# A four-stage graph attention network with feed-forward layers and multi-head attention

A Trainium2 kernel in raw Bass, and a series of changes to it. Each change is traced through the code, then its result is given.

The kernel works through the batch in pairs, slot 0 and slot 1, with separate buffers such as `X`, `X1`, `R`, `T` and `PT` for each slot. One list, `order`, names the stages of both slots, and every compute engine walks that list in the same order, so that one slot's matmuls run beside the other slot's softmax and layer norm. Each slot alternates between two PSUM banks in `work`, ordered by the counts `filled` and `evacuated`, and accumulates in `acc`, ordered by `acc_filled` and `acc_evacuated`. Before the loop `dve` folds the attention vectors into extra columns of `w0_sb` and `wg_sb`. `sp` loads `x` and stores `X[s]` to `out`, and the `sent` semaphores tell `dve` when `X[s]` may be overwritten.

## The inputs

The reference program's inputs, by name, type and shape:

~~~text
x: float32 [16, 512, 256]
adj: int32 [16, 512, 512]
L0_gnn_w: float32 [256, 256]
L0_gnn_a1: float32 [256, 1]
L0_gnn_a2: float32 [256, 1]
L1_gnn_attn_w: float32 [3, 512]
L1_gnn_attn_b: float32 [3]
L1_gnn_W1: float32 [3, 256, 1024]
L1_gnn_b1: float32 [3, 1024]
L1_gnn_W2: float32 [3, 1024, 256]
L1_gnn_b2: float32 [3, 256]
L1_gnn_g1: float32 [3, 256]
L1_gnn_beta1: float32 [3, 256]
L1_gnn_g2: float32 [3, 256]
L1_gnn_beta2: float32 [3, 256]
L2_gnn_W: float32 [256, 256]
L2_gnn_a: float32 [512, 1]
L3_gnn_Wq: float32 [256, 256]
L3_gnn_Wk: float32 [256, 256]
L3_gnn_Wv: float32 [256, 256]
L3_gnn_Wo: float32 [256, 256]
~~~

## The kernel

This version passes the check below.

~~~python
from contextlib import ExitStack
import concourse.bass as bass
from concourse import mybir
F32 = mybir.dt.float32
BF16 = mybir.dt.bfloat16
I32 = mybir.dt.int32
ALU = mybir.AluOpType
ACT = mybir.ActivationFunctionType
P = 128
MASKED = -1e30
LOWEST = -3e38
EPS = 1e-5
TOPK = 16
ALPHA = {"L0": 0.1, "L1.0": 0.2, "L1.1": 0.2, "L1.2": 0.2, "L2": 0.2}
SLOTS = 2
class Events:
    def __init__(self, sems, events, first=0):
        self.sems, self.first, self.base, total = sems, first, {}, 0
        for key, count in events:
            self.base[key] = total
            total += count
        self.per_batch = total
    def index(self, key, n=0):
        return self.base[key] + n
    def value(self, it, key, n=0):
        return it * self.per_batch + (self.first + self.base[key] + n + 1)
def build(nc, x, adj, w0, a01, a02, attn_w, attn_b, w1, b1, w2, b2, g1, beta1, g2, beta2,
          w2g, a2g, wq, wk, wv, wo, out):
    B, N, D = x.shape
    L, _, F = w1.shape
    NT = N // P
    DC = D // P
    FC = F // P
    NH = 8
    DK = D // NH
    HPC = P // DK
    DA = D + 2
    PAIRS = B // SLOTS
    L1K = [f"L1.{l}" for l in range(L)]
    ATT = ["L0"] + L1K + ["L2"]
    HEADS = [f"head{h}" for h in range(NH)]
    order = []
    def add(slot, key, *stages):
        order.extend((slot, stage, key) for stage in stages)
    A, Bs = 0, 1
    add(A, "L0", "masks", "xT", "hid", "bc")
    add(Bs, "L0", "masks", "xT", "hid", "bc")
    add(A, "L0", "pT", "agg")
    add(Bs, "L0", "pT", "agg")
    add(A, "L1.0", "xT", "s", "bc")
    add(A, "L1.0", "pT", "agg")
    def weave(f, fk, a, ak):
        mid = "s" if ak in L1K else "hid"
        add(f, fk, "hT", "ffn1a")
        add(a, ak, "xT")
        add(f, fk, "ffn1b")
        add(a, ak, mid, "bc")
        add(f, fk, "ffn2a")
        add(a, ak, "pT", "agg")
        add(f, fk, "ffn2b")
    for l in range(L):
        weave(A, L1K[l], Bs, L1K[l])
        weave(Bs, L1K[l], A, (L1K + ["L2"])[l + 1])
    add(A, "L3", "xT", "qkv")
    add(Bs, "L2", "xT", "hid", "bc")
    add(A, HEADS[0], "scores")
    add(Bs, "L2", "pT", "agg")
    add(A, HEADS[0], "pT", "pv")
    add(Bs, "L3", "xT", "qkv")
    for h in range(1, NH):
        add(A, HEADS[h], "scores")
        if h > 1:
            add(Bs, HEADS[h - 2], "pT", "pv")
        add(Bs, HEADS[h - 1], "scores")
        add(A, HEADS[h], "pT", "pv")
    add(Bs, HEADS[NH - 2], "pT", "pv")
    add(Bs, HEADS[NH - 1], "scores")
    add(A, "L3", "norm", "proj")
    add(Bs, HEADS[NH - 1], "pT", "pv")
    add(Bs, "L3", "norm", "proj")
    with ExitStack() as ctx:
        def sb(name, shape, dt=F32):
            return ctx.enter_context(nc.sbuf_tensor(name, shape, dt))
        def pair(name, shape, dt=F32):
            return [sb(f"{name}_{s}", shape, dt) for s in range(SLOTS)]
        def sem(name):
            return ctx.enter_context(nc.semaphore(name))
        def signal(name, events, first=0):
            return Events([sem(f"{name}_{s}") for s in range(SLOTS)], events, first)
        ident = sb("ident", [P, P])
        no_diag = sb("no_diag", [P, P], BF16)
        minus_half = sb("minus_half", [P, NT])
        w0_sb = sb("w0_sb", [P, DC, DA])
        wg_sb = sb("wg_sb", [P, DC, DA])
        aw_sb = sb("aw_sb", [P, L, DC, 2])
        ab_sb = sb("ab_sb", [P, L, NT, 2])
        w1_sb = sb("w1_sb", [P, L, DC, F])
        b1_sb = sb("b1_sb", [P, L, FC])
        w2_sb = sb("w2_sb", [P, L, FC, D])
        g1t_sb = sb("g1t_sb", [P, L, DC])
        beta1t_sb = sb("beta1t_sb", [P, L, DC])
        g1_sb = sb("g1_sb", [P, L, D])
        c1_sb = sb("c1_sb", [P, L, D])
        g2_sb = sb("g2_sb", [P, L, D])
        beta2_sb = sb("beta2_sb", [P, L, D])
        wq_sb = sb("wq_sb", [P, DC, D])
        wk_sb = sb("wk_sb", [P, DC, D])
        wv_sb = sb("wv_sb", [P, DC, D])
        wo_sb = sb("wo_sb", [P, DC, D])
        gT = sb("gT", [P, FC, N])
        HX = pair("HX", [P, NT, D])
        X = pair("X", [P, NT, D])
        X1 = pair("X1", [P, NT, D])
        R = pair("R", [P, NT, D])
        XT = pair("XT", [P, DC, N])
        V = pair("V", [P, NT, DA])
        T = pair("T", [P, NT, N])
        PT = pair("PT", [P, NT, N])
        neg0 = pair("neg0", [P, NT, N], BF16)
        neg1 = pair("neg1", [P, NT, N], BF16)
        s12 = pair("s12", [P, NT, 2])
        row_max = pair("row_max", [P, NT])
        neg_z = pair("neg_z", [P, NT])
        alpha_target = pair("alpha_target", [P, NT])
        neg_max = pair("neg_max", [P, NT])
        den = pair("den", [P, NT])
        rden = pair("rden", [P, NT])
        top = pair("top", [P, NT, TOPK])
        stats = pair("stats", [P, NT, 6])
        mean_var = pair("mean_var", [P, NT, 2])
        var_eps = pair("var_eps", [P, NT])
        rstd = pair("rstd", [P, NT])
        has_edge = pair("has_edge", [P, NT])
        edge_nan = pair("edge_nan", [P, NT])
        den3 = pair("den3", [P, NT, NH])
        rden3 = pair("rden3", [P, NT, NH])
        QT = [R[s][:].rearrange("p a b -> p (a b)").rearrange("p (c n) -> p c n", c=DC) for s in range(SLOTS)]
        KT = [X[s][:].rearrange("p a b -> p (a b)").rearrange("p (c n) -> p c n", c=DC) for s in range(SLOTS)]
        work = [[ctx.enter_context(nc.psum_tensor(f"work_{s}_{i}", [P, N], F32)) for i in range(2)]
                for s in range(SLOTS)]
        acc = [[ctx.enter_context(nc.psum_tensor(f"acc_{s}_{i}", [P, 2, D], F32)) for i in range(NT // 2)]
               for s in range(SLOTS)]
        loaded = sem("loaded")
        consts = sem("consts")
        folded = sem("folded")
        held = sem("held")
        x_in = signal("x_in", [("L0", 16)])
        adj_in = signal("adj_in", [("L0", 16)])
        sent = signal("sent", [("L3", 16)], first=16)
        masked = signal("masked", [("L0", 3)])
        uses = []
        for k in ATT:
            uses += [(f"xT {k}", DC), (f"s {k}", 1) if k in L1K else (f"v {k}", NT), (f"bc {k}", 1), (f"pT {k}", NT)]
            if k in L1K:
                uses += [(f"hT {k}", DC), (f"g {k}", FC)]
        uses += [("xT L3", DC), ("q L3", DC), ("k L3", DC), ("v L3", NT)]
        for k in HEADS:
            uses += [(f"scores {k}", NT), (f"pT {k}", NT)]
        uses += [("oT L3", DC)]
        turn = Events(None, uses)
        assert turn.per_batch % 2 == 0
        per_bank = turn.per_batch // 2
        filled = [[sem(f"filled_{s}_{i}") for i in range(2)] for s in range(SLOTS)]
        evacuated = [[sem(f"evacuated_{s}_{i}") for i in range(2)] for s in range(SLOTS)]
        acc_uses = [("L0", 1)] + [(k + c, 1) for k in L1K for c in ("", " ffn")] + [("L2", 1), ("heads", 1), ("L3", 1)]
        acc_filled = signal("acc_filled", acc_uses)
        acc_evacuated = signal("acc_evacuated", acc_uses, first=1)
        neg_z_ready = signal("neg_z_ready", [(k, 1) for k in ATT])
        neg_max_ready = signal("neg_max_ready", [(k, 1) for k in ATT + HEADS])
        edge_step = signal("edge_step", [("L0", 3)])
        topk_step = signal("topk_step", [("L2", 3 * NT)])
        alpha_target_ready = signal("alpha_target_ready", [(k, 1) for k in ATT])
        alpha_z_done = signal("alpha_z_done", [(k, NT) for k in ATT])
        lrelu_done = signal("lrelu_done", [(k, NT) for k in ATT])
        exp_done = signal("exp_done", [(k, NT) for k in ATT + HEADS])
        kept = signal("kept", [("L2", NT)])
        rden_ready = signal("rden_ready", [(k, 1) for k in ATT + ["L3"]])
        elu_step = signal("elu_step", [("L0", 2), ("L2", 2)])
        sum_ready = signal("sum_ready", [(k, 1) for k in ("L0", "L1", "L2")])
        norms = [(k, 1) for k in ["L0"] + [q + c for q in L1K for c in (" h", " x")] + ["L1", "L2", "L3"]]
        stats_ready = signal("stats_ready", norms)
        mean_ready = signal("mean_ready", norms)
        var_ready = signal("var_ready", norms)
        rstd_ready = signal("rstd_ready", norms)
        normed = signal("normed", norms)
        affine_half = signal("affine_half", [(k + c, 1) for k in L1K for c in (" h", " x")])
        affine_done = signal("affine_done", [(k + c, 1) for k in L1K for c in (" h", " x")])
        def wait(eng, sig, s, it, key, n=0):
            eng.wait_ge(sig.sems[s], sig.value(it, key, n))
        def hold(dve):
            dve.sem_inc(held, 1)
        def bank_of(key, n=0):
            i = turn.index(key, n)
            return i % 2, i // 2
        def fill(pe, s, it, key, n=0):
            b, k = bank_of(key, n)
            pe.wait_ge(evacuated[s][b], it * per_bank + (k + 1))
            return work[s][b], filled[s][b]
        def evacuate(eng, s, it, key, n=0):
            b, k = bank_of(key, n)
            eng.wait_ge(filled[s][b], it * per_bank + (k + 1))
            return work[s][b], evacuated[s][b]
        def wait_evacuated(eng, s, it, key, n=0):
            b, k = bank_of(key, n)
            eng.wait_ge(evacuated[s][b], it * per_bank + (k + 2))
        def target_score(s, key, t):
            return s12[s][:, t, 0:1] if key in L1K else V[s][:, t, D:D + 1]
        SOURCE = {"L0": HX, "L1.0": X1, "L1.1": X, "L1.2": X, "L2": X1, "L3": X1}
        def wait_source(eng, s, it, key):
            if key == "L0":
                wait(eng, x_in, s, it, "L0", 15)
            elif key in ("L1.1", "L1.2"):
                wait(eng, affine_done, s, it, L1K[L1K.index(key) - 1] + " x")
            else:
                wait(eng, normed, s, it, {"L1.0": "L0", "L2": "L1", "L3": "L2"}[key])
        def walk(it, stages):
            for s, stage, key in order:
                if stage in stages:
                    stages[stage](s, it, key)
        N_LOADS = 6 + L * (2 * DC + 5 + 5) + 4
        N_CONSTS = 5
        N_FOLDED = 4 * DC + 2 * L + 1
        block = ctx.enter_context(nc.Block())
        @block.sync
        def _(sp):
            n_loads = [0]
            def load(dst, src):
                sp.dma_start(dst, src).then_inc(loaded, 16)
                n_loads[0] += 1
            def load_columns(dst, src):
                sp.dma_start(dst, src.rearrange("(c p) -> p c", p=P), allow_slow_non_contiguous=True)\
                    .then_inc(loaded, 16)
                n_loads[0] += 1
            def load_x(s, it):
                sp.dma_start(HX[s][:], x[it * SLOTS + s].rearrange("(t p) d -> p t d", p=P)).then_inc(x_in.sems[s], 16)
            def row(src):
                return src.rearrange("(o d) one -> o (d one)", o=1)
            for s in range(SLOTS):
                sp.sem_inc(sent.sems[s], 16)
            load_x(0, 0)
            load(w0_sb[:, :, 0:D], w0.rearrange("(c p) n -> p c n", p=P))
            load(gT[:, 0, 0:D], row(a01).broadcast_to([P, D]))
            load(gT[:, 1, 0:D], row(a02).broadcast_to([P, D]))
            load(gT[:, 2, 0:2 * D], row(a2g).broadcast_to([P, 2 * D]))
            load(gT[:, 3, 0:L], attn_b.rearrange("(o l) -> o l", o=1).broadcast_to([P, L]))
            load(wg_sb[:, :, 0:D], w2g.rearrange("(c p) n -> p c n", p=P))
            load_x(1, 0)
            for l in range(L):
                for half in range(2):
                    for c in range(DC):
                        load(aw_sb[:, l, c, half:half + 1],
                             attn_w[l, half * D + c * P:half * D + (c + 1) * P].rearrange("(p one) -> p one", one=1))
                load(w1_sb[:, l], w1[l].rearrange("(c p) f -> p c f", p=P))
                load(w2_sb[:, l], w2[l].rearrange("(c p) n -> p c n", p=P))
                load_columns(b1_sb[:, l], b1[l])
                load_columns(g1t_sb[:, l], g1[l])
                load_columns(beta1t_sb[:, l], beta1[l])
                for dst, src in ((g1_sb[:, l], g1), (c1_sb[:, l], beta1), (gT[:, 4 + l, 0:D], b2),
                                 (g2_sb[:, l], g2), (beta2_sb[:, l], beta2)):
                    load(dst, src[l:l + 1, :].broadcast_to([P, D]))
            for dst, src in ((wq_sb, wq), (wk_sb, wk), (wv_sb, wv), (wo_sb, wo)):
                load(dst[:], src.rearrange("(c p) n -> p c n", p=P))
            assert n_loads[0] == N_LOADS
            def store(s, it):
                wait(sp, normed, s, it, "L3")
                sp.dma_start(out[it * SLOTS + s].rearrange("(t p) d -> p t d", p=P), X[s][:]).then_inc(sent.sems[s], 16)
            with sp.Fori(0, PAIRS - 1) as it:
                for s in range(SLOTS):
                    wait(sp, normed, s, it, "L1")
                    load_x(s, it + 1)
                for s in range(SLOTS):
                    store(s, it)
            for s in range(SLOTS):
                store(s, PAIRS - 1)
            for s in range(SLOTS):
                wait(sp, sent, s, PAIRS - 1, "L3", 15)
        @block.gpsimd
        def _(pool):
            def load_adj(s, it):
                pool.dma_start(neg1[s][:], adj[it * SLOTS + s].rearrange("(t p) j -> p t j", p=P))\
                    .then_inc(adj_in.sems[s], 16)
            for s in range(SLOTS):
                load_adj(s, 0)
            pool.memset(ident[:], 0.0).then_inc(consts, 1)
            pool.memset(no_diag[:], 1.0).then_inc(consts, 1)
            pool.memset(minus_half[:], -0.5).then_inc(consts, 1)
            pool.wait_ge(consts, 3)
            for m, fill_with in ((ident, 1.0), (no_diag, 0.0)):
                pool.affine_select(out=m[:], in_=m[:], compare_op=ALU.not_equal, fill=fill_with, base=0,
                                   pattern=[[-1, P]], channel_multiplier=1).then_inc(consts, 1)
            pool.wait_ge(consts, N_CONSTS)
            pool.wait_ge(folded, N_FOLDED)
            def rsqrt(s, it, key):
                wait(pool, var_ready, s, it, key)
                pool.tensor_tensor(rstd[s][:], var_eps[s][:], minus_half[:], ALU.pow).then_inc(rstd_ready.sems[s], 1)
            def affine(s, it, key, dst, src, gain, shift):
                l = L1K.index(key[:4])
                wait(pool, normed, s, it, key)
                pool.tensor_tensor(dst[:], src[:], gain[:, l:l + 1, :].broadcast_to([P, NT, D]), ALU.mult)\
                    .then_inc(affine_half.sems[s], 1)
                wait(pool, affine_half, s, it, key)
                pool.tensor_tensor(dst[:], dst[:], shift[:, l:l + 1, :].broadcast_to([P, NT, D]), ALU.add)\
                    .then_inc(affine_done.sems[s], 1)
            def agg(s, it, key):
                if key in L1K:
                    rsqrt(s, it, key + " h")
                    affine(s, it, key + " h", R[s], HX[s], g1_sb, c1_sb)
                else:
                    rsqrt(s, it, key)
            def ffn2b(prefetch):
                def stage(s, it, key):
                    rsqrt(s, it, key + " x")
                    affine(s, it, key + " x", X[s], X[s], g2_sb, beta2_sb)
                    if key == L1K[-1]:
                        rsqrt(s, it, "L1")
                        if prefetch:
                            load_adj(s, it + 1)
                return stage
            with pool.Fori(0, PAIRS - 1) as it:
                walk(it, {"agg": agg, "ffn2b": ffn2b(True), "proj": rsqrt})
            walk(PAIRS - 1, {"agg": agg, "ffn2b": ffn2b(False), "proj": rsqrt})
        @block.vector
        def _(dve):
            dve.wait_ge(loaded, 16 * N_LOADS)
            for c in range(DC):
                for half in range(2):
                    dve.tensor_tensor_reduce(X1[half][:, c, :], w0_sb[:, c, 0:D], gT[:, half, 0:D], 1.0, 0.0,
                                             ALU.mult, ALU.add, w0_sb[:, c, D + half:D + half + 1]).then_inc(folded, 1)
                    dve.tensor_tensor_reduce(X1[half][:, DC + c, :], wg_sb[:, c, 0:D], gT[:, 2, half * D:(half + 1) * D],
                                             1.0, 0.0, ALU.mult, ALU.add,
                                             wg_sb[:, c, D + half:D + half + 1]).then_inc(folded, 1)
            for l in range(L):
                dve.tensor_tensor(c1_sb[:, l], c1_sb[:, l], gT[:, 4 + l, 0:D], ALU.add).then_inc(folded, 1)
            dve.memset(ab_sb[:], 0.0).then_inc(folded, 1)
            dve.wait_ge(folded, 4 * DC + L + 1)
            for l in range(L):
                dve.tensor_copy(ab_sb[:, l, :, 0], gT[:, 3, l:l + 1].broadcast_to([P, NT])).then_inc(folded, 1)
            dve.wait_ge(folded, N_FOLDED)
            dve.wait_ge(consts, N_CONSTS)
            for s in range(SLOTS):
                dve.memset(den[s][:], 0.0).then_inc(evacuated[s][0], 1)
                dve.memset(rden[s][:], 0.0).then_inc(evacuated[s][1], 1)
                dve.memset(neg_z[s][:], 0.0).then_inc(acc_evacuated.sems[s], 1)
            def make_masks(s, it, key):
                wait(dve, adj_in, s, it, "L0", 15)
                dve.tensor_scalar(neg0[s][:], neg1[s][:], 0.0, MASKED, ALU.is_equal, ALU.mult).then_inc(masked.sems[s], 1)
                wait(dve, masked, s, it, "L0", 0)
                dve.tensor_copy(neg1[s][:], neg0[s][:]).then_inc(masked.sems[s], 1)
                wait(dve, masked, s, it, "L0", 1)
                for t in range(NT):
                    last = dve.tensor_tensor(neg1[s][:, t, t * P:(t + 1) * P], neg0[s][:, t, t * P:(t + 1) * P],
                                             no_diag[:], ALU.mult)
                last.then_inc(masked.sems[s], 1)
                wait(dve, masked, s, it, "L0", 2)
            def x_transposed(s, it, key):
                bank, done = evacuate(dve, s, it, f"xT {key}", 1)
                dve.tensor_copy(XT[s][:, 1, :], bank[:]).then_inc(done, 1)
            def scores_of_x(s, it, key):
                bank, done = evacuate(dve, s, it, f"s {key}")
                dve.tensor_tensor(s12[s][:], bank[:, 0:NT * 2].rearrange("p (t k) -> p t k", k=2),
                                  ab_sb[:, L1K.index(key)], ALU.add).then_inc(done, 1)
            def masked_max(s, it, key):
                bank, done = evacuate(dve, s, it, f"bc {key}")
                neg = neg1 if key in L1K else neg0
                hold(dve)
                for t in range(NT):
                    last = dve.tensor_tensor_reduce(T[s][:, t, :], bank[:], neg[s][:, t, :], 1.0, LOWEST,
                                                    ALU.add, ALU.max, row_max[s][:, t:t + 1])
                last.then_inc(done, 1)
                wait_evacuated(dve, s, it, f"bc {key}")
                target = s12[s][:, :, 0] if key in L1K else V[s][:, :, D]
                dve.scalar_tensor_tensor(neg_z[s][:], row_max[s][:], -1.0, target, ALU.mult, ALU.subtract)\
                    .then_inc(neg_z_ready.sems[s], 1)
                if key == "L0":
                    dve.tensor_scalar(has_edge[s][:], row_max[s][:], 0.5 * MASKED, None, ALU.is_gt)\
                        .then_inc(edge_step.sems[s], 1)
                    wait(dve, edge_step, s, it, "L0", 0)
                    dve.reciprocal(edge_nan[s][:], has_edge[s][:]).then_inc(edge_step.sems[s], 1)
                    wait(dve, edge_step, s, it, "L0", 1)
                    dve.tensor_tensor(edge_nan[s][:], edge_nan[s][:], has_edge[s][:], ALU.mult)\
                        .then_inc(edge_step.sems[s], 1)
                if key == "L2":
                    for t in range(NT):
                        dve.max(top[s][:, t, 0:8], T[s][:, t, :]).then_inc(topk_step.sems[s], 1)
                    for t in range(NT):
                        wait(dve, topk_step, s, it, "L2", t)
                        hold(dve)
                        dve.match_replace(PT[s][:, t, :], top[s][:, t, 0:8], T[s][:, t, :], LOWEST)\
                            .then_inc(topk_step.sems[s], 1)
                    for t in range(NT):
                        wait(dve, topk_step, s, it, "L2", NT + t)
                        hold(dve)
                        dve.max(top[s][:, t, 8:16], PT[s][:, t, :]).then_inc(topk_step.sems[s], 1)
                    wait(dve, topk_step, s, it, "L2", 3 * NT - 1)
                dve.tensor_scalar(alpha_target[s][:], target, ALPHA[key], None, ALU.mult)\
                    .then_inc(alpha_target_ready.sems[s], 1)
                wait(dve, neg_z_ready, s, it, key)
                dve.scalar_tensor_tensor(neg_max[s][:], neg_z[s][:], ALPHA[key], neg_z[s][:], ALU.mult, ALU.min)\
                    .then_inc(neg_max_ready.sems[s], 1)
                for t in range(NT):
                    wait(dve, alpha_z_done, s, it, key, t)
                    dve.scalar_tensor_tensor(PT[s][:, t, :], T[s][:, t, :], target_score(s, key, t), PT[s][:, t, :],
                                             ALU.add, ALU.max).then_inc(lrelu_done.sems[s], 1)
            def weights_transposed(s, it, key):
                if key == "L2":
                    for t in range(NT):
                        wait(dve, exp_done, s, it, key, t)
                        dve.scalar_tensor_tensor(T[s][:, t, :], T[s][:, t, :], top[s][:, t, TOPK - 1:TOPK],
                                                 PT[s][:, t, :], ALU.is_ge, ALU.mult).then_inc(kept.sems[s], 1)
                if key in ATT:
                    wait(dve, exp_done, s, it, key, NT - 1)
                    dve.reciprocal(rden[s][:], den[s][:]).then_inc(rden_ready.sems[s], 1)
                for j in range(1, NT, 2):
                    bank, done = evacuate(dve, s, it, f"pT {key}", j)
                    dve.tensor_copy(PT[s][:, j, :], bank[:]).then_inc(done, 1)
            def layer_norm(s, it, key, dst):
                for t in range(NT):
                    last = dve.bn_stats(stats[s][:, t, :], R[s][:, t, :])
                last.then_inc(stats_ready.sems[s], 1)
                wait(dve, stats_ready, s, it, key)
                hold(dve)
                for t in range(NT):
                    last = dve.bn_aggr(mean_var[s][:, t, :], stats[s][:, t, :])
                last.then_inc(mean_ready.sems[s], 1)
                wait(dve, mean_ready, s, it, key)
                dve.tensor_scalar(var_eps[s][:], mean_var[s][:, :, 1], EPS, None, ALU.add).then_inc(var_ready.sems[s], 1)
                wait(dve, rstd_ready, s, it, key)
                for t in range(NT):
                    last = dve.tensor_scalar(dst[:, t, :], R[s][:, t, :], mean_var[s][:, t, 0:1], rstd[s][:, t:t + 1],
                                             ALU.subtract, ALU.mult)
                last.then_inc(normed.sems[s], 1)
            def agg(s, it, key):
                if key in L1K:
                    wait_source(dve, s, it, key)
                    wait(dve, rden_ready, s, it, key)
                    wait(dve, acc_filled, s, it, key)
                    for t in range(NT):
                        last = dve.scalar_tensor_tensor(R[s][:, t, :], acc[s][t // 2][:, t % 2, :], rden[s][:, t:t + 1],
                                                        SOURCE[key][s][:, t, :], ALU.mult, ALU.add)
                    last.then_inc(acc_evacuated.sems[s], 1)
                    wait(dve, acc_evacuated, s, it, key)
                    layer_norm(s, it, key + " h", HX[s])
                else:
                    E = T[s][:, :, 0:D]
                    wait(dve, acc_evacuated, s, it, key)
                    dve.tensor_scalar(E, E, 1.0, -1.0, ALU.min, ALU.add).then_inc(elu_step.sems[s], 1)
                    wait(dve, elu_step, s, it, key, 0)
                    dve.tensor_tensor(R[s][:], R[s][:], E, ALU.max).then_inc(elu_step.sems[s], 1)
                    wait(dve, elu_step, s, it, key, 1)
                    dve.tensor_tensor(R[s][:], R[s][:], SOURCE[key][s][:], ALU.add).then_inc(sum_ready.sems[s], 1)
                    wait(dve, sum_ready, s, it, key)
                    layer_norm(s, it, key, X1[s])
            def h_transposed(s, it, key):
                l = L1K.index(key)
                bank, done = evacuate(dve, s, it, f"hT {key}", 1)
                dve.tensor_scalar(XT[s][:, 1, :], bank[:], g1t_sb[:, l, 1:2], beta1t_sb[:, l, 1:2], ALU.mult, ALU.add)\
                    .then_inc(done, 1)
            def after_ffn(s, it, key):
                wait(dve, affine_done, s, it, key + " h")
                wait(dve, acc_filled, s, it, key + " ffn")
                for i in range(NT // 2):
                    last = dve.tensor_tensor(R[s][:, 2 * i:2 * i + 2, :], acc[s][i][:], R[s][:, 2 * i:2 * i + 2, :],
                                             ALU.add)
                last.then_inc(acc_evacuated.sems[s], 1)
                wait(dve, acc_evacuated, s, it, key + " ffn")
                if key == L1K[0]:
                    dve.wait_ge(sent.sems[s], it * 16 + 16)
                layer_norm(s, it, key + " x", X[s])
                if key == L1K[-1]:
                    wait(dve, affine_done, s, it, key + " x")
                    dve.tensor_tensor(R[s][:], X[s][:], X1[s][:], ALU.add).then_inc(sum_ready.sems[s], 1)
                    wait(dve, sum_ready, s, it, "L1")
                    layer_norm(s, it, "L1", X1[s])
            def qkv(s, it, key):
                for c in range(DC):
                    bank, done = evacuate(dve, s, it, "k L3", c)
                    dve.tensor_copy(KT[s][:, c, :], bank[:]).then_inc(done, 1)
            def head_scores(s, it, key):
                for t in range(NT):
                    bank, done = evacuate(dve, s, it, f"scores {key}", t)
                    hold(dve)
                    dve.tensor_tensor_reduce(T[s][:, t, :], bank[:], neg0[s][:, t, :], 1.0, LOWEST, ALU.add, ALU.max,
                                             row_max[s][:, t:t + 1]).then_inc(done, 1)
                wait_evacuated(dve, s, it, f"scores {key}", NT - 2)
                wait_evacuated(dve, s, it, f"scores {key}", NT - 1)
                dve.tensor_scalar(neg_max[s][:], row_max[s][:], -1.0, None, ALU.mult).then_inc(neg_max_ready.sems[s], 1)
            def head_outputs(s, it, key):
                wait(dve, exp_done, s, it, HEADS[-1], NT - 1)
                dve.reciprocal(rden3[s][:], den3[s][:]).then_inc(rden_ready.sems[s], 1)
                wait(dve, rden_ready, s, it, "L3")
                wait(dve, acc_filled, s, it, "heads")
                for i in range(NT // 2):
                    per_head = rden3[s][:, 2 * i:2 * i + 2, :].rearrange("p t (h o) -> p (t h) o", o=1)
                    last = dve.tensor_tensor(
                        R[s][:, 2 * i:2 * i + 2, :].rearrange("p t (h k) -> p (t h) k", k=DK),
                        acc[s][i][:].rearrange("p t (h k) -> p (t h) k", k=DK),
                        per_head.broadcast_to([P, 2 * NH, DK]), ALU.mult)
                last.then_inc(acc_evacuated.sems[s], 1)
                bank, done = evacuate(dve, s, it, "oT L3", 1)
                dve.tensor_scalar(XT[s][:, 1, :], bank[:], 0.0, None, ALU.max).then_inc(done, 1)
            def after_proj(s, it, key):
                wait(dve, acc_filled, s, it, "L3")
                for t in range(NT):
                    last = dve.scalar_tensor_tensor(R[s][:, t, :], X1[s][:, t, :], edge_nan[s][:, t:t + 1],
                                                    acc[s][t // 2][:, t % 2, :], ALU.mult, ALU.add)
                last.then_inc(acc_evacuated.sems[s], 1)
                wait(dve, acc_evacuated, s, it, "L3")
                layer_norm(s, it, "L3", X[s])
            with dve.Fori(0, PAIRS) as it:
                walk(it, {"masks": make_masks, "xT": x_transposed, "s": scores_of_x, "bc": masked_max,
                          "pT": weights_transposed, "agg": agg, "hT": h_transposed, "ffn2b": after_ffn, "qkv": qkv,
                          "scores": head_scores, "norm": head_outputs, "proj": after_proj})
        @block.scalar
        def _(act):
            act.wait_ge(loaded, 16 * N_LOADS)
            act.wait_ge(folded, N_FOLDED)
            def x_transposed(s, it, key):
                bank, done = evacuate(act, s, it, f"xT {key}", 0)
                act.activation(XT[s][:, 0, :], bank[:], ACT.Copy).then_inc(done, 1)
            def projected(s, it, key):
                for t in range(NT):
                    bank, done = evacuate(act, s, it, f"v {key}", t)
                    act.activation(V[s][:, t, :], bank[:, 0:DA], ACT.Copy).then_inc(done, 1)
            def softmax(s, it, key):
                wait(act, alpha_target_ready, s, it, key)
                for t in range(NT):
                    act.activation(PT[s][:, t, :], T[s][:, t, :], ACT.Identity, bias=alpha_target[s][:, t:t + 1],
                                   scale=ALPHA[key]).then_inc(alpha_z_done.sems[s], 1)
                dst = PT if key == "L2" else T
                for t in range(NT):
                    wait(act, lrelu_done, s, it, key, t)
                    act.activation(dst[s][:, t, :], PT[s][:, t, :], ACT.Exp, bias=neg_max[s][:, t:t + 1],
                                   accum_out=den[s][:, t:t + 1]).then_inc(exp_done.sems[s], 1)
            def weights_transposed(s, it, key):
                for j in range(0, NT, 2):
                    bank, done = evacuate(act, s, it, f"pT {key}", j)
                    act.activation(PT[s][:, j, :], bank[:], ACT.Copy).then_inc(done, 1)
            def agg(s, it, key):
                if key in L1K:
                    return
                wait(act, rden_ready, s, it, key)
                wait(act, acc_filled, s, it, key)
                for t in range(NT):
                    act.activation(R[s][:, t, :], acc[s][t // 2][:, t % 2, :], ACT.Copy, scale=rden[s][:, t:t + 1])
                for t in range(NT):
                    last = act.activation(T[s][:, t, 0:D], acc[s][t // 2][:, t % 2, :], ACT.Exp,
                                          scale=rden[s][:, t:t + 1])
                last.then_inc(acc_evacuated.sems[s], 1)
            def h_transposed(s, it, key):
                l = L1K.index(key)
                bank, done = evacuate(act, s, it, f"hT {key}", 0)
                act.activation(XT[s][:, 0, :], bank[:], ACT.Identity, scale=g1t_sb[:, l, 0:1],
                               bias=beta1t_sb[:, l, 0:1]).then_inc(done, 1)
            def gelu(part):
                def stage(s, it, key):
                    l = L1K.index(key)
                    for f in part:
                        bank, done = evacuate(act, s, it, f"g {key}", f)
                        act.activation(gT[:, f, :], bank[:], ACT.Gelu, bias=b1_sb[:, l, f:f + 1]).then_inc(done, 1)
                return stage
            def qkv(s, it, key):
                for c in range(DC):
                    bank, done = evacuate(act, s, it, "q L3", c)
                    act.activation(QT[s][:, c, :], bank[:], ACT.Copy, scale=float(DK) ** -0.5).then_inc(done, 1)
                for t in range(NT):
                    bank, done = evacuate(act, s, it, "v L3", t)
                    act.activation(V[s][:, t, 0:D], bank[:, 0:D], ACT.Copy).then_inc(done, 1)
            def head_exp(s, it, key):
                wait(act, neg_max_ready, s, it, key)
                h = HEADS.index(key)
                for t in range(NT):
                    act.activation(T[s][:, t, :], T[s][:, t, :], ACT.Exp, bias=neg_max[s][:, t:t + 1],
                                   accum_out=den3[s][:, t, h:h + 1]).then_inc(exp_done.sems[s], 1)
            def outputs_transposed(s, it, key):
                bank, done = evacuate(act, s, it, "oT L3", 0)
                act.activation(XT[s][:, 0, :], bank[:], ACT.Relu).then_inc(done, 1)
            with act.Fori(0, PAIRS) as it:
                walk(it, {"xT": x_transposed, "hid": projected, "bc": softmax, "pT": weights_transposed, "agg": agg,
                          "hT": h_transposed, "ffn1a": gelu(range(FC // 2)), "ffn1b": gelu(range(FC // 2, FC)),
                          "qkv": qkv, "scores": head_exp, "norm": outputs_transposed})
        @block.tensor
        def _(pe):
            pe.wait_ge(loaded, 16 * N_LOADS)
            pe.wait_ge(consts, N_CONSTS)
            pe.wait_ge(folded, N_FOLDED)
            def transpose_tiles(s, it, key, n, src, c):
                bank, done = fill(pe, s, it, key, n)
                for t in range(NT):
                    last = pe.transpose(bank[:, t * P:(t + 1) * P], src[:, t, c * P:(c + 1) * P], ident[:])
                last.then_inc(done, 1)
            def acc_fill(s, it, key):
                pe.wait_ge(acc_evacuated.sems[s], acc_evacuated.value(it, key) - 1)
            def wait_xT(s, it, key):
                for c in range(DC):
                    wait_evacuated(pe, s, it, key, c)
            def xT(s, it, key):
                wait_source(pe, s, it, key)
                for c in range(DC):
                    transpose_tiles(s, it, f"xT {key}", c, SOURCE[key][s], c)
            def project(s, it, key, weights, columns):
                for t in range(NT):
                    bank, done = fill(pe, s, it, key, t)
                    for c in range(DC):
                        last = pe.matmul(bank[:, 0:columns], XT[s][:, c, t * P:(t + 1) * P], weights[:, c, 0:columns],
                                         start=(c == 0), stop=(c == DC - 1))
                    last.then_inc(done, 1)
            def hid(s, it, key):
                wait_xT(s, it, f"xT {key}")
                project(s, it, f"v {key}", w0_sb if key == "L0" else wg_sb, DA)
            def scores_of_x(s, it, key):
                wait_xT(s, it, f"xT {key}")
                bank, done = fill(pe, s, it, f"s {key}")
                for t in range(NT):
                    for c in range(DC):
                        last = pe.matmul(bank[:, 2 * t:2 * t + 2], XT[s][:, c, t * P:(t + 1) * P],
                                         aw_sb[:, L1K.index(key), c, :], start=(c == 0), stop=(c == DC - 1))
                last.then_inc(done, 1)
            def broadcast(s, it, key):
                if key in L1K:
                    wait_evacuated(pe, s, it, f"s {key}")
                else:
                    for t in range(NT - 2, NT):
                        wait_evacuated(pe, s, it, f"v {key}", t)
                bank, done = fill(pe, s, it, f"bc {key}")
                for t in range(NT):
                    col = s12[s][:, t, 1:2] if key in L1K else V[s][:, t, D + 1:D + 2]
                    last = pe.transpose(bank[:, t * P:(t + 1) * P], col.broadcast_to([P, P]), ident[:])
                last.then_inc(done, 1)
            def weights_transposed(s, it, key):
                wait(pe, kept if key == "L2" else exp_done, s, it, key, NT - 1)
                for j in range(NT):
                    transpose_tiles(s, it, f"pT {key}", j, T[s], j)
            def agg(s, it, key):
                acc_fill(s, it, key)
                src = SOURCE[key] if key in L1K else V
                for j in range(NT):
                    wait_evacuated(pe, s, it, f"pT {key}", j)
                    for t in range(NT):
                        last = pe.matmul(acc[s][t // 2][:, t % 2, :], PT[s][:, j, t * P:(t + 1) * P], src[s][:, j, 0:D],
                                         start=(j == 0 and t % 2 == 0), stop=(j == NT - 1), skip_group_check=True)
                last.then_inc(acc_filled.sems[s], 1)
            def h_transposed(s, it, key):
                wait(pe, normed, s, it, key + " h")
                for c in range(DC):
                    transpose_tiles(s, it, f"hT {key}", c, HX[s], c)
            def ffn1(part):
                def stage(s, it, key):
                    l = L1K.index(key)
                    wait_xT(s, it, f"hT {key}")
                    for f in part:
                        bank, done = fill(pe, s, it, f"g {key}", f)
                        for c in range(DC):
                            last = pe.matmul(bank[:], w1_sb[:, l, c, f * P:(f + 1) * P], XT[s][:, c, :],
                                             start=(c == 0), stop=(c == DC - 1))
                        last.then_inc(done, 1)
                return stage
            def ffn2(part):
                def stage(s, it, key):
                    l = L1K.index(key)
                    if part[0] == 0:
                        acc_fill(s, it, key + " ffn")
                    for f in part:
                        wait_evacuated(pe, s, it, f"g {key}", f)
                        for t in range(NT):
                            last = pe.matmul(acc[s][t // 2][:, t % 2, :], gT[:, f, t * P:(t + 1) * P], w2_sb[:, l, f, :],
                                             start=(f == 0 and t % 2 == 0), stop=(f == FC - 1), skip_group_check=True)
                    if part[-1] == FC - 1:
                        last.then_inc(acc_filled.sems[s], 1)
                return stage
            def qkv(s, it, key):
                wait_xT(s, it, "xT L3")
                for name, weights in (("q L3", wq_sb), ("k L3", wk_sb)):
                    for m in range(DC):
                        bank, done = fill(pe, s, it, name, m)
                        for c in range(DC):
                            last = pe.matmul(bank[:], weights[:, c, m * P:(m + 1) * P], XT[s][:, c, :],
                                             start=(c == 0), stop=(c == DC - 1))
                        last.then_inc(done, 1)
                project(s, it, "v L3", wv_sb, D)
            def head_scores(s, it, key):
                h = HEADS.index(key)
                m, r = h // HPC, h % HPC * DK
                for t in range(NT):
                    bank, done = fill(pe, s, it, f"scores {key}", t)
                    pe.matmul(bank[:], QT[s][r:r + DK, m, t * P:(t + 1) * P], KT[s][r:r + DK, m, :],
                              start=True, stop=True).then_inc(done, 1)
            def head_output(s, it, key):
                h = HEADS.index(key)
                if h == 0:
                    acc_fill(s, it, "heads")
                for j in range(NT):
                    wait_evacuated(pe, s, it, f"pT {key}", j)
                    for t in range(NT):
                        last = pe.matmul(acc[s][t // 2][:, t % 2, h * DK:(h + 1) * DK], PT[s][:, j, t * P:(t + 1) * P],
                                         V[s][:, j, h * DK:(h + 1) * DK], start=(j == 0 and t % 2 == 0),
                                         stop=(j == NT - 1), skip_group_check=True)
                if h == NH - 1:
                    last.then_inc(acc_filled.sems[s], 1)
            def outputs_transposed(s, it, key):
                wait(pe, acc_evacuated, s, it, "heads")
                for c in range(DC):
                    transpose_tiles(s, it, "oT L3", c, R[s], c)
            def proj(s, it, key):
                wait_xT(s, it, "oT L3")
                acc_fill(s, it, "L3")
                for t in range(NT):
                    for c in range(DC):
                        last = pe.matmul(acc[s][t // 2][:, t % 2, :], XT[s][:, c, t * P:(t + 1) * P], wo_sb[:, c, :],
                                         start=(c == 0 and t % 2 == 0), stop=(c == DC - 1), skip_group_check=True)
                last.then_inc(acc_filled.sems[s], 1)
            with pe.Fori(0, PAIRS) as it:
                walk(it, {"xT": xT, "hid": hid, "s": scores_of_x, "bc": broadcast, "pT": weights_transposed, "agg": agg,
                          "hT": h_transposed, "ffn1a": ffn1(range(FC // 2)), "ffn1b": ffn1(range(FC // 2, FC)),
                          "ffn2a": ffn2(range(FC // 2)), "ffn2b": ffn2(range(FC // 2, FC)), "qkv": qkv,
                          "scores": head_scores, "pv": head_output, "norm": outputs_transposed, "proj": proj})
_INS = ["x", "adj", "L0_gnn_w", "L0_gnn_a1", "L0_gnn_a2", "L1_gnn_attn_w", "L1_gnn_attn_b", "L1_gnn_W1",
        "L1_gnn_b1", "L1_gnn_W2", "L1_gnn_b2", "L1_gnn_g1", "L1_gnn_beta1", "L1_gnn_g2", "L1_gnn_beta2",
        "L2_gnn_W", "L2_gnn_a", "L3_gnn_Wq", "L3_gnn_Wk", "L3_gnn_Wv", "L3_gnn_Wo"]
def kernel(**inputs):
    import numpy as np
    import concourse.bacc as bacc
    from concourse.bass_utils import run_bass_kernel_spmd as run
    nc = bacc.Bacc("TRN2", target_bir_lowering=False, num_devices=1)
    arrays, args = {}, []
    for name in _INS:
        a = np.ascontiguousarray(inputs[name])
        arrays[f"in_{name}"] = a
        args.append(nc.dram_tensor(f"in_{name}", a.shape, mybir.dt.from_np(a.dtype), kind="ExternalInput").ap())
    out = nc.dram_tensor("out", arrays["in_x"].shape, F32, kind="ExternalOutput").ap()
    build(nc, *args, out)
    r = run(nc, [arrays], core_ids=[0])
    return r.results[0]["out"]
~~~

## The check

Each version is built for the chip and then run in the instruction-level simulator with its race detector on. The run must end, and the outputs must be finite and agree with the reference within bounds. A version can fail by a data race (a PSUM bank conflict among them), a semaphore race, a deadlock, NaN or inf, wrong values, a read of memory that it has not written, or a refusal by the build. The simulator fills memory that was never written with NaN and refuses most reads of bytes that still belong to an earlier tile.

## Change 1, to the kernel above

~~~diff
--- before.py
+++ after.py
@@ -146,7 +146,7 @@
         held = sem("held")
         x_in = signal("x_in", [("L0", 16)])
         adj_in = signal("adj_in", [("L0", 16)])
-        sent = signal("sent", [("L3", 16)], first=16)
+        sent = signal("sent", [("L3", 16)])
         masked = signal("masked", [("L0", 3)])
         uses = []
         for k in ATT:
@@ -235,8 +235,6 @@
                 sp.dma_start(HX[s][:], x[it * SLOTS + s].rearrange("(t p) d -> p t d", p=P)).then_inc(x_in.sems[s], 16)
             def row(src):
                 return src.rearrange("(o d) one -> o (d one)", o=1)
-            for s in range(SLOTS):
-                sp.sem_inc(sent.sems[s], 16)
             load_x(0, 0)
             load(w0_sb[:, :, 0:D], w0.rearrange("(c p) n -> p c n", p=P))
             load(gT[:, 0, 0:D], row(a01).broadcast_to([P, D]))
@@ -464,7 +462,7 @@
                 last.then_inc(acc_evacuated.sems[s], 1)
                 wait(dve, acc_evacuated, s, it, key + " ffn")
                 if key == L1K[0]:
-                    dve.wait_ge(sent.sems[s], it * 16 + 16)
+                    dve.wait_ge(sent.sems[s], it * 16)
                 layer_norm(s, it, key + " x", X[s])
                 if key == L1K[-1]:
                     wait(dve, affine_done, s, it, key + " x")
~~~

The change drops the initial `sp.sem_inc(sent.sems[s], 16)` together with `first=16`, and lowers the wait in `after_ffn` from `it * 16 + 16` to `it * 16`. Two things are to be checked: whether the `after_ffn` wait lets `layer_norm` overwrite `X[s]` only after the previous iteration's `store` has read it, and whether the final `sent` wait on `sp` is met only by the last `store`.

`signal("sent", [("L3", 16)])` counts 16 events per pair, and each `store(s, it)` adds 16 to `sent.sems[s]`, so stores 0 to `it` - 1 bring the count to `it * 16`. The wait `dve.wait_ge(sent.sems[s], it * 16)` asks for 0 in pair 0, which no store precedes, and for 16 in pair 1. Store `it` cannot add to that count early: it waits for `normed` "L3", which `after_proj` raises on `dve` behind `after_ffn` of the same pair. The count therefore needs all 16 increments of every earlier store, and `layer_norm(s, it, key + " x", X[s])` stands behind the wait.

The closing wait uses `sent.value(PAIRS - 1, "L3", 15)`, which is `(PAIRS - 1) * 16 + (0 + 0 + 15 + 1)`, or `PAIRS * 16`. `sp` issues `PAIRS - 1` stores per slot in the loop and one after it, which makes `PAIRS * 16` increments. The wait takes every one of them, the last store's 16 included.

Verdict: it passes the check.

Result: the version passed the check.

## Change 2, to the kernel above

~~~diff
--- before.py
+++ after.py
@@ -324,9 +324,9 @@
             dve.wait_ge(loaded, 16 * N_LOADS)
             for c in range(DC):
                 for half in range(2):
-                    dve.tensor_tensor_reduce(X1[half][:, c, :], w0_sb[:, c, 0:D], gT[:, half, 0:D], 1.0, 0.0,
+                    dve.tensor_tensor_reduce(X1[0][:, 0, :], w0_sb[:, c, 0:D], gT[:, half, 0:D], 1.0, 0.0,
                                              ALU.mult, ALU.add, w0_sb[:, c, D + half:D + half + 1]).then_inc(folded, 1)
-                    dve.tensor_tensor_reduce(X1[half][:, DC + c, :], wg_sb[:, c, 0:D], gT[:, 2, half * D:(half + 1) * D],
+                    dve.tensor_tensor_reduce(X1[0][:, 1, :], wg_sb[:, c, 0:D], gT[:, 2, half * D:(half + 1) * D],
                                              1.0, 0.0, ALU.mult, ALU.add,
                                              wg_sb[:, c, D + half:D + half + 1]).then_inc(folded, 1)
             for l in range(L):
~~~

The change sends the elementwise results of all the folding `tensor_tensor_reduce` calls to two rows, `X1[0][:, 0, :]` and `X1[0][:, 1, :]`, in place of a separate row each. Two things are to be checked: whether successive writes of one `X1[0]` row need no wait between them on `dve`, and whether every row of `X1` is rewritten by `layer_norm` before anything reads it.

`tensor_tensor_reduce` writes its products to the first argument and its sum to a column of `w0_sb` or `wg_sb`. With `DC` at 2 the loops write `X1[0][:, 0, :]` four times and `X1[0][:, 1, :]` four times. At `c` 0, `half` 0 writes row 0 and row 1, and `half` 1 writes row 0 again. The wait before them is `dve.wait_ge(loaded, 16 * N_LOADS)`, and the next, `dve.wait_ge(folded, 4 * DC + L + 1)`, follows the whole loop. The Trainium skill's page "VectorE: DVE Perf Modes" makes an instruction with no wait in front of it start after all earlier ones have finished only when it is held, through differing start quadrants. Here every operand starts at partition 0 and the scalars are immediates. Nothing orders the second write of row 0 after the first, which is a data race on `X1[0]`.

In `agg` for "L0", `layer_norm(s, it, key, X1[s])` rewrites all `NT` rows behind the `folded` wait, and `xT` for "L1.0" reads them after `normed` "L0". The products are discarded, so a chip would not be harmed; only the simulator's ordering rule is broken.

Verdict: it fails with a data race.

Result: the version failed with a data race.

~~~text
RaceCondition: Single-core race (core 0)
WRITE(X1_0) without proper synchronization with prior op WRITE(X1_0) which is DVE instruction #1, but this WRITE is only synchronized with DVE instructions through #0.
Prior Instruction I-413 : DVE TENSOR_TENSOR_REDUCE wait:S[loaded]>=832 out=[dt.float32@X1_0_set:[[1024, 128], [1, 256]], dt.float32@w0_sb_set+256:[[516, 128], [1, 1]]] in=[dt.float32@w0_sb_set:[[516, 128], [1, 256]], dt.float32@gT_set:[[4096, 128], [1, 256]], 0, 1] isa_opcode=174 verify=True op_name=TENSOR_TENSOR_REDUCE rd1_en=True subdim=0 shape=CustomDveShape.TTSS imm2=0.0 row=1 perf_max=0 stateful=False 
[cut]
~~~

## Change 3, on top of change 1

~~~diff
--- before.py
+++ after.py
@@ -360,7 +360,6 @@
             def masked_max(s, it, key):
                 bank, done = evacuate(dve, s, it, f"bc {key}")
                 neg = neg1 if key in L1K else neg0
-                hold(dve)
                 for t in range(NT):
                     last = dve.tensor_tensor_reduce(T[s][:, t, :], bank[:], neg[s][:, t, :], 1.0, LOWEST,
                                                     ALU.add, ALU.max, row_max[s][:, t:t + 1])
@@ -382,7 +381,6 @@
                         dve.max(top[s][:, t, 0:8], T[s][:, t, :]).then_inc(topk_step.sems[s], 1)
                     for t in range(NT):
                         wait(dve, topk_step, s, it, "L2", t)
-                        hold(dve)
                         dve.match_replace(PT[s][:, t, :], top[s][:, t, 0:8], T[s][:, t, :], LOWEST)\
                             .then_inc(topk_step.sems[s], 1)
                     for t in range(NT):
@@ -678,6 +676,10 @@
             def head_scores(s, it, key):
                 h = HEADS.index(key)
                 m, r = h // HPC, h % HPC * DK
+                if h == 0:
+                    for c in range(DC):
+                        wait_evacuated(pe, s, it, "q L3", c)
+                        wait_evacuated(pe, s, it, "k L3", c)
                 for t in range(NT):
                     bank, done = fill(pe, s, it, f"scores {key}", t)
                     pe.matmul(bank[:], QT[s][r:r + DK, m, t * P:(t + 1) * P], KT[s][r:r + DK, m, :],
@@ -686,6 +688,8 @@
                 h = HEADS.index(key)
                 if h == 0:
                     acc_fill(s, it, "heads")
+                    for t in range(NT - 2, NT):
+                        wait_evacuated(pe, s, it, "v L3", t)
                 for j in range(NT):
                     wait_evacuated(pe, s, it, f"pT {key}", j)
                     for t in range(NT):
~~~

The change removes `hold(dve)` from `masked_max` before `tensor_tensor_reduce` and `match_replace`, and adds `wait_evacuated` calls on `pe` in `head_scores` and `head_output` at head 0. Two things are to be checked: whether both instructions still read their inputs only after the `filled` and `topk_step` waits, and whether the `evacuated` counts now awaited are reached without further work from `pe`.

`hold` adds to `held`, while `masked_max` waits on `filled`, `evacuated`, `edge_step`, `topk_step`, `neg_z_ready` and `alpha_z_done`, so no awaited count changes. `evacuate` still puts `eng.wait_ge(filled[s][b], it * per_bank + (k + 1))` ahead of the `tensor_tensor_reduce` loop. Each `match_replace` still follows `wait(dve, topk_step, s, it, "L2", t)`, whose value `it * 3 * NT + t + 1` is the increment of `dve.max` number `t`. VectorE's queue is strict FIFO, so neither instruction passes its wait.

`uses` lists "q L3", "k L3" and "v L3" with 2, 2 and `NT` entries, then the head 0 scores, on alternating banks. `fill` for entry `k` of a bank waits for `it * per_bank + (k + 1)`, the same number that `wait_evacuated` asks for entry `k` - 1. `project` thus met the counts of "k L3" when it filled "v L3" 0 and 1; those of "q L3" are lower on the same banks. The head 0 score fills met the counts of "v L3" `NT - 2` and `NT - 1` before `pv`. These counts only rise, so `pe` finds every added wait already satisfied.

Verdict: it passes the check.

Result: the version passed the check.

## Change 4, on top of change 3

~~~diff
--- before.py
+++ after.py
@@ -322,9 +322,9 @@
             dve.wait_ge(loaded, 16 * N_LOADS)
             for c in range(DC):
                 for half in range(2):
-                    dve.tensor_tensor_reduce(X1[half][:, c, :], w0_sb[:, c, 0:D], gT[:, half, 0:D], 1.0, 0.0,
+                    dve.tensor_tensor_reduce(X1[0][:, 0, :], w0_sb[:, c, 0:D], gT[:, half, 0:D], 1.0, 0.0,
                                              ALU.mult, ALU.add, w0_sb[:, c, D + half:D + half + 1]).then_inc(folded, 1)
-                    dve.tensor_tensor_reduce(X1[half][:, DC + c, :], wg_sb[:, c, 0:D], gT[:, 2, half * D:(half + 1) * D],
+                    dve.tensor_tensor_reduce(X1[0][:, 1, :], wg_sb[:, c, 0:D], gT[:, 2, half * D:(half + 1) * D],
                                              1.0, 0.0, ALU.mult, ALU.add,
                                              wg_sb[:, c, D + half:D + half + 1]).then_inc(folded, 1)
             for l in range(L):
@@ -360,6 +360,7 @@
             def masked_max(s, it, key):
                 bank, done = evacuate(dve, s, it, f"bc {key}")
                 neg = neg1 if key in L1K else neg0
+                hold(dve)
                 for t in range(NT):
                     last = dve.tensor_tensor_reduce(T[s][:, t, :], bank[:], neg[s][:, t, :], 1.0, LOWEST,
                                                     ALU.add, ALU.max, row_max[s][:, t:t + 1])
@@ -381,6 +382,7 @@
                         dve.max(top[s][:, t, 0:8], T[s][:, t, :]).then_inc(topk_step.sems[s], 1)
                     for t in range(NT):
                         wait(dve, topk_step, s, it, "L2", t)
+                        hold(dve)
                         dve.match_replace(PT[s][:, t, :], top[s][:, t, 0:8], T[s][:, t, :], LOWEST)\
                             .then_inc(topk_step.sems[s], 1)
                     for t in range(NT):
~~~

The change points the folding `tensor_tensor_reduce` outputs at two shared rows of `X1[0]` and puts `hold(dve)` back in two places in `masked_max`. Two things are to be checked: whether repeated writes to one `X1[0]` row are safe with no wait between them on `dve`, and whether the added `held` increments leave every wait in `masked_max` ahead of the instruction it guards.

The folding loops make `4 * DC` calls, eight with `DC` at 2, and their products go to `X1[0][:, 0, :]` and `X1[0][:, 1, :]` in turn. The first call, with `gT[:, 0, 0:D]`, and the third, with `gT[:, 1, 0:D]`, both write row 0. Each call raises `folded`, but `dve` first waits on it in `dve.wait_ge(folded, 4 * DC + L + 1)`, after all eight. The Trainium skill's page "VectorE: DVE Perf Modes" calls the drain between operations a start-to-start gap and no data-visibility fence, and holds an instruction only for differing start quadrants. These operands all start at partition 0 with immediate scalars. The third call's write is thus unordered against the first's: a data race on `X1[0]` before the pair loop begins. Sums go to separate columns and `layer_norm` for "L0" rewrites `X1[0]` before it is read, so only the simulator's rule is broken; a chip would not be harmed.

In `masked_max` the stream is wait, `dve.sem_inc(held, 1)`, then the guarded instruction, for `filled` and for `topk_step` alike. `held` is in neither count, so that place is in order.

Verdict: it fails with a data race.

Result: the version failed with a data race.

~~~text
RaceCondition: Single-core race (core 0)
WRITE(X1_0) without proper synchronization with prior op WRITE(X1_0) which is DVE instruction #1, but this WRITE is only synchronized with DVE instructions through #0.
Prior Instruction I-411 : DVE TENSOR_TENSOR_REDUCE wait:S[loaded]>=832 out=[dt.float32@X1_0_set:[[1024, 128], [1, 256]], dt.float32@w0_sb_set+256:[[516, 128], [1, 1]]] in=[dt.float32@w0_sb_set:[[516, 128], [1, 256]], dt.float32@gT_set:[[4096, 128], [1, 256]], 0, 1] isa_opcode=174 verify=True op_name=TENSOR_TENSOR_REDUCE rd1_en=True subdim=0 shape=CustomDveShape.TTSS imm2=0.0 row=1 perf_max=0 stateful=False 
[cut]
~~~
